# A change to a kernel

A Trainium2 kernel in raw Bass. Each change is traced through the code before it is run; then its result is given, and at the end why.

## The inputs

From the reference program:

~~~python
kernel_name = 'mk_gnn_preln_d1_gnn_r8_851e41'
_drawn_inputs = setup_inputs
def setup_inputs(seed: int=0):
    np.random.seed(seed)
    _w = jnp.asarray
    def _rec_inputs():
        import jax
        import jax.numpy as jnp
        _gk = jax.random.key(seed)
        x = -0.000202 + 1 * jax.random.normal(jax.random.fold_in(_gk, 1), (12500, 128), jnp.float32)
        src = jax.random.randint(jax.random.fold_in(_gk, 2), (200000,), 0, 12500, jnp.int32)
        dst = jnp.minimum((12500 * jax.random.uniform(jax.random.fold_in(_gk, 3), (200000,)) ** 2.0).astype(jnp.int32), 99999)
        _o = jnp.argsort(dst, stable=True)
        src = src[_o]
        dst = dst[_o]
        edge_attr_64 = 0.000155561 + 1.00019 * jax.random.normal(jax.random.fold_in(_gk, 11), (200000, 64), jnp.float32)
        return (x, src, dst, edge_attr_64)
    x, src, dst, edge_attr_64 = _rec_inputs()
    def _L0_gnn_setup():
        import jax, jax.numpy as jnp
        import numpy as np
        N_NODES, N_EDGES = (6250, 75000)
        NODE_DIM, EDGE_DIM = (128, 64)
        H, HD = (4, 32)
        key = jax.random.key(seed)
        k = jax.random.split(key, 6)
        node_features = jax.random.normal(k[0], (N_NODES, NODE_DIM), jnp.float32)
        edge_indices = jax.random.randint(k[1], (2, N_EDGES), 0, N_NODES, jnp.int32)
        edge_features = jax.random.normal(k[2], (N_EDGES, EDGE_DIM), jnp.float32)
        W_node = jax.random.normal(k[3], (H * HD, NODE_DIM), jnp.float32) / np.sqrt(NODE_DIM).astype(np.float32)
        W_edge = jax.random.normal(k[4], (H * HD, EDGE_DIM), jnp.float32) / np.sqrt(EDGE_DIM).astype(np.float32)
        a = jax.random.normal(k[5], (H, 3 * HD), jnp.float32)
        return {'node_features': node_features, 'edge_indices': edge_indices, 'edge_features': edge_features, 'W_node': W_node, 'W_edge': W_edge, 'a': a}
    _L0_gnn_all = _L0_gnn_setup()
    _L0_gnn_in = {k: v for k, v in _L0_gnn_all.items() if k in ('W_node', 'W_edge', 'a')}
    del _L0_gnn_all
    return {'x': x, 'src': src, 'dst': dst, 'edge_attr_64': edge_attr_64, 'L0_gnn_W_node': _L0_gnn_in['W_node'], 'L0_gnn_W_edge': _L0_gnn_in['W_edge'], 'L0_gnn_a': _L0_gnn_in['a']}
def setup_inputs(seed=0):
    import zlib
    import numpy as np
    out = dict(_drawn_inputs(seed))
    spreads = {}
    factors = {}
    for name, (base, spread) in spreads.items():
        noise = np.random.default_rng([zlib.crc32(name.encode()), seed]).standard_normal(out[name].shape)
        drawn = base * np.exp(spread * noise) if base else spread * noise
        out[name] = jnp.asarray(drawn.astype(out[name].dtype))
    for name, factor in factors.items():
        out[name] = (out[name] * factor).astype(out[name].dtype)
    return out
~~~

## The kernel

This version passes the check below. Parts that the changes do not touch are left out, as marked.

~~~python
import concourse.bass as bass
from concourse import mybir
from contextlib import ExitStack
N_NODES, N_EDGES, NODE_DIM, EDGE_DIM = 12500, 200000, 128, 64
HEADS, HD = 4, 32
P = 128
N_BLOCKS = -(-N_NODES // P)
N_TILES = -(-N_EDGES // P)
TB = -(-(N_TILES + N_BLOCKS - 1) // P)
NS = TB * P
G = 32
GS = G // 2
NG = NS // G
HG = HEADS * G
C = 32
NTG = -(-N_TILES // G)
AHEAD = 3
ROW = NODE_DIM + HEADS
HC = HD + 1
ACC = HEADS * HC
PAD_DST = 1 << 20
NODE_GROUP = 7
N_NODE_GROUPS = N_BLOCKS // NODE_GROUP
EPS = 1e-5
def gat_kernel(nc, x, src, dst, ea, w_node, w_edge, a, out):
    f32, bf16, i32 = mybir.dt.float32, mybir.dt.bfloat16, mybir.dt.int32
    ALU = mybir.AluOpType
    ACT = mybir.ActivationFunctionType
    X = mybir.AxisListType.X
    ds = bass.ds
    table = nc.dram_tensor("node_table", [N_BLOCKS * P, ROW], f32, kind="Internal").ap()
    edge_rows = nc.dram_tensor("edge_scores", [NTG * P, P], f32, kind="Internal").ap()
    flags = nc.dram_tensor("chunk_flags", [NG, 2, P], f32, kind="Internal").ap()
    ctx = ExitStack()
    with ctx:
        def sb(name, shape, dt):
            return ctx.enter_context(nc.sbuf_tensor(name, shape, dt))
        def pb(name, shape, dt=f32):
            return ctx.enter_context(nc.psum_tensor(name, shape, dt))
        def sem(name):
            return ctx.enter_context(nc.semaphore(name))
# ... lines 42 to 46 left out
        onehot = sb("onehot", [P, 3, 3, P], f32)
        onehot_t = sb("onehot_t", [P, GS, P], bf16)
        eattr = sb("eattr", [P, 2, 4, 4 * P], f32)
        edge_out = sb("edge_out", [G, 2, 4 * P], f32)
        edge_t = sb("edge_t", [P, 2, P], f32)
        edge_idx = sb("edge_idx", [P, NG], i32)
        src_i = sb("src_i", [P, NS], i32)
        rel_s = sb("rel_s", [P, NS], bf16)
        last_s = sb("last_s", [P, NS], f32)
# ... lines 56 to 59 left out
        ident = sb("ident", [P, P], f32)
        ident_b = sb("ident_b", [P, P], bf16)
        iota = sb("iota", [P, 2 * P], f32)
        pcol = sb("pcol", [P, 1], f32)
# ... lines 64 to 72 left out
        tgt_slot = sb("tgt_slot", [P, 3 * HEADS, G], bf16)
        te, zs, z, arg_t, arg, enm, lastex, m = (sb(n, [P, HG], f32) for n in ("te", "zs", "z", "arg_t", "arg", "enm", "lastex", "m"))
# ... lines 75 to 77 left out
        rmax, rm1, mx, from_first, from_last = (sb(n, [P, HG], f32) for n in ("rmax", "rm1", "mx", "from_first", "from_last"))
        ends = sb("ends", [P, 2, C], f32)
        ends_t, ends_back, cols = (sb(n, [P, 2 * C], f32) for n in ("ends_t", "ends_back", "cols"))
# ... lines 81 to 85 left out
        bank = [pb(f"bank{i}", [P, 512]) for i in range(6)]
        ps_oht = pb("ps_oht", [P, GS, P], bf16)
        def v3(t, cols):
            return t.rearrange("p (a c) -> p a c", c=cols)
# ... lines 90 to 99 left out
        of_flat = onehot[:, :, :, :].rearrange("p a s r -> p (a s r)")
# ... lines 101 to 109 left out
        tile_s, tile_here = t_b, t_c
        i_firstkey, key_t = oh_flat[:, 0:NS], oh_flat[:, NS:2 * NS]
        with ExitStack() as stage:
            def ssem(name):
                return stage.enter_context(nc.semaphore(name))
            def ssb(name, shape, dt):
                return stage.enter_context(nc.sbuf_tensor(name, shape, dt))
# ... lines 117 to 123 left out
            chunk_keys = ot_flat[0:C, 0:4 * P].rearrange("p (e b x) -> p e b x", e=2, b=2)
            prev_keys = ot_flat[0:C, 4 * P:6 * P].rearrange("p (b x) -> p b x", b=2)
            one_key = ot_flat[0:C, 6 * P:8 * P].rearrange("p (b x) -> p b x", b=2)
            here, group_tile, part, row_no, pos = (of_flat[:, (6 * P + 64 * n):(6 * P + 64 * n) + w] for n, w in enumerate((G, NG, NG, NG, G)))
            pos_sum, quarter = of_flat[:, 6 * P + 320:6 * P + 321], of_flat[:, 6 * P + 321:6 * P + 322]
            chunk_flags = of_flat[0:C, 2 * P:6 * P].rearrange("p (b e x) -> p b e x", b=2, e=2)
            s_w, s_ints, s_amat0, s_a = ssem("weights_loaded"), ssem("ints_loaded"), ssem("a_zeroed"), ssem("a_loaded")
            s_prev, s_next, s_prev_free = ssem("prev_loaded"), ssem("next_loaded"), ssem("other_ints_free")
# ... lines 132 to 136 left out
            def tiles(n):
                return dst[n:n + NS * P].rearrange("(k q p) -> q k p", q=P, p=P)
            with nc.Block() as block:
                @block.sync
                def _(sp):
                    sp.dma_start(v3(i_dst, P), tiles(1)).then_inc(s_ints, 16)
                    sp.dma_start(v3(i_src, P), src.rearrange("(k q p) -> q k p", q=P, p=P)).then_inc(s_ints, 16)
                    sp.dma_start(v3(i_other, P), tiles(0)).then_inc(s_prev, 16)
                    sp.dma_start(wn[:, :], w_node).then_inc(s_w, 16)
                    for j in range(2):
                        sp.dma_start(we2[:, j, :], w_edge).then_inc(s_w, 16)
                    sp.wait_ge(s_amat0, 1)
                    for h in range(HEADS):
                        sp.dma_start(a_mat[h * HD:(h + 1) * HD, h:3 * HEADS:HEADS],
                                     a[h, :].rearrange("(s d) -> d s", s=3),
                                     allow_slow_non_contiguous=True).then_inc(s_a, 16)
                    sp.wait_ge(s_prev_free, 1)
                    sp.dma_start(v3(i_other, P), tiles(2)).then_inc(s_next, 16)
                    sp.wait_ge(s_chunk, 1)
                    sp.dma_start(prev_keys[1:C, :, 0:1], chunk_keys[0:C - 1, 1, :, P - 1:P], allow_slow_non_contiguous=True).then_inc(s_prevkey, 16)
                    sp.dma_start(prev_keys[0:1, 1, 0:1], chunk_keys[C - 1:C, 1, 0, P - 1:P]).then_inc(s_prevkey, 16)
                    sp.wait_ge(s_flags, 1)
                    for b in range(2):
                        w = min(C, NG - b * C)
                        sp.dma_start(flags[b * C:b * C + w, :, :], chunk_flags[0:w, b, :, :]).then_inc(s_flags_out, 16)
                    sp.wait_ge(s_flags_out, 32)
                @block.gpsimd
                def _(pool):
                    pool.memset(ident[:, :], 0.0).then_inc(s_id0, 1)
                    pool.wait_ge(s_id0, 1)
                    pool.affine_select(out=ident[:, :], in_=ident[:, :], compare_op=ALU.not_equal, fill=1.0,
                                       base=0, pattern=[[-1, P]], channel_multiplier=1).then_inc(s_id, 1)
                    for n, (view, pattern, base_, mult) in enumerate((
                            (i_iota, [[1, 2 * P]], 0, 0), (i_iota[:, 0:1], [[1, 1]], 0, 1),
                            (i_iota[:, 0:TB], [[P, TB]], 0, 1), (i_iota[:, 0:TB], [[P, TB]], 0, 0))):
                        if n:
                            pool.wait_ge(s_iota_free, n)
                        pool.iota(view, pattern=pattern, base=base_, channel_multiplier=mult).then_inc(s_iota, 1)
                    pool.wait_ge(s_iota_free, 4)
                    pool.iota(block_s[:, :].bitcast(i32), pattern=[[1, NS]], base=0, channel_multiplier=0).then_inc(s_iota, 1)
                    pool.wait_ge(s_iota_free, 5)
                    pool.iota(v3(block_s[:, :].bitcast(i32), P), pattern=[[P * P, TB], [1, P]], base=0,
                              channel_multiplier=P).then_inc(s_iota, 1)
                @block.vector
                def _(dve):
                    step = [0]
                    def link(ins):
                        step[0] += 1
                        ins.then_inc(s_dve, 1)
                        dve.wait_ge(s_dve, step[0])
                    V = nc.vector
# ... lines 188 to 247 left out
                    for k in range(TB):
# ... lines 249 to 257 left out
                        V.tensor_copy(i_firstkey[:, c], bank[3][:, 0:P])
                        V.tensor_copy(tile_s[:, c], bank[3][:, P:2 * P]).then_inc(s_selfree, 1)
                    dve.wait_ge(s_selfree, 2 * TB)
                    link(V.tensor_scalar(block_1h[:, :], block_s[:, :], pcol[:, 0:1], None, ALU.is_equal))
                    link(V.tensor_scalar(block_row[:, :], block_s[0:1, :], float(N_BLOCKS), None, ALU.min))
                    link(V.scalar_tensor_tensor(out=slot_no[:, :], in0=block_s[:, :], scalar=-float(P), in1=i_firstkey,
                                                op0=ALU.mult, op1=ALU.add))
                    link(V.tensor_scalar(first_ind[:, :], slot_no[:, 0:NS:G], pcol[:, 0:1], None, ALU.is_equal))
                    link(V.reduce_sum(here, ident[:, :].rearrange("p (q s) -> p s q", s=G), X))
                    link(V.tensor_tensor(v3(tile_here, G), v3(tile_s, G), here.unsqueeze(1).broadcast_to((P, NG, G)), ALU.mult))
                    link(V.reduce_sum(group_tile, v3(tile_here, G), X))
                    link(V.tensor_copy(part.bitcast(i32), group_tile))
                    link(V.tensor_scalar(part.bitcast(i32), part.bitcast(i32), 3, None, ALU.logical_shift_right))
                    link(V.tensor_copy(row_no, part.bitcast(i32)))
                    link(V.scalar_tensor_tensor(out=part, in0=row_no, scalar=24.0, in1=group_tile, op0=ALU.mult, op1=ALU.add))
                    link(V.tensor_tensor(pos, here, iota[:, 0:G], ALU.mult))
                    link(V.reduce_sum(pos_sum, pos, X))
                    link(V.tensor_tensor(pos_sum, pcol[:, :], pos_sum, ALU.subtract))
                    link(V.tensor_scalar(quarter, pos_sum, 0.25, None, ALU.mult))
                    link(V.tensor_scalar(edge_idx[:, :], part, quarter, None, ALU.add))
                    link(V.transpose(key_t, key_s))
                    link(V.memset(end_keys, 0.0))
                    key_v = key_t.rearrange("p (b x) -> p b x", x=C)
# ... lines 281 to 301 left out
                def _(pe):
                    T = nc.tensor
# ... lines 304 to 323 left out
                    def bc(t):
                        return t.broadcast_to((P, P))
# ... lines 326 to 339 left out
        with ExitStack() as stage:
            def ssem(name):
                return stage.enter_context(nc.semaphore(name))
            def ssb(name, shape, dt):
                return stage.enter_context(nc.sbuf_tensor(name, shape, dt))
            W = NODE_GROUP
            WP = NODE_DIM + 2 * HEADS
            WD = W * NODE_DIM
# ... lines 348 to 360 left out
            def bcw(t):
                return t.unsqueeze(2).broadcast_to((P, W, NODE_DIM))
            def h_bank(n):
                return bank[2 + n // 3][:, (n % 3) * WP:(n % 3 + 1) * WP]
            with nc.Block() as block:
                @block.gpsimd
                def _(pool):
                    pool.memset(acc[:, :], 0.0).then_inc(s_acc0, 1)
                @block.sync
                def _(sp):
                    def load(g, q):
                        sp.dma_start(xg[:, q, :, :], x_g[g, :, :, :] if isinstance(g, int) else x_g[ds(g, 1), :, :, :].rearrange("g p i d -> (g p) i d")).then_inc(s_x[q], 16)
                    def store(g, q):
                        sp.dma_start(tab_g[g, :, :, :] if isinstance(g, int) else tab_g[ds(g, 1), :, :, :].rearrange("g p i d -> (g p) i d"), rows[:, q, :, :]).then_inc(s_rows[q], 16)
                    load(0, 0)
                    load(1, 1)
                    for g in range(N_NODE_GROUPS):
                        if g + 2 < N_NODE_GROUPS:
                            sp.wait_ge(s["centered"], g + 1)
                            load(g + 2, g % 2)
                        if g:
                            sp.wait_ge(s["rows1"], g)
                            store(g - 1, (g - 1) % 2)
                    sp.wait_ge(s["rows1"], N_NODE_GROUPS)
                    store(N_NODE_GROUPS - 1, (N_NODE_GROUPS - 1) % 2)
                    for q in range(2):
                        sp.wait_ge(s_rows[q], 16 * (N_NODE_GROUPS // 2))
                @block.vector
                def _(dve):
                    V = nc.vector
# ... lines 391 to 445 left out
                def _(act):
                    S = nc.scalar
                    def square(g):
                        act.wait_ge(s["centered"], g + 1)
                        if g:
                            act.wait_ge(s["varsum"], g)
                        S.activation(sq[:, :, :], xc[g % 2], ACT.Square).then_inc(s["squared"], 1)
                    square(0)
                    for g in range(N_NODE_GROUPS):
                        act.wait_ge(s["var"], g + 1)
                        S.activation(st[:, 4, :], st[:, 3, :], ACT.Sqrt).then_inc(s["std"], 1)
                        if g + 1 < N_NODE_GROUPS:
                            square(g + 1)
                        act.wait_ge(s["hn_t_ps"], g + 1)
                        if g:
                            act.wait_ge(s["h_ps"], g)
                        S.activation(hn_t[:, 0:4 * P], bank[0][:, :], ACT.Relu)
                        S.activation(hn_t[:, 4 * P:], bank[1][:, 0:3 * P], ACT.Relu).then_inc(s["hn_t"], 1)
                @block.tensor
                def _(pe):
                    T = nc.tensor
                    for g in range(N_NODE_GROUPS):
                        pe.wait_ge(s["hn"], g + 1)
                        if g:
                            pe.wait_ge(s["hn_t"], g)
                        for n in range(W):
                            last = T.transpose(bank[n // 4][:, (n % 4) * P:(n % 4 + 1) * P], hn[:, n, :], ident[:, :])
                        last.then_inc(s["hn_t_ps"], 1)
                        pe.wait_ge(s["hn_t"], g + 1)
                        if g:
                            pe.wait_ge(s["tgt"], g)
                        for n in range(W):
                            last = T.matmul(h_bank(n), hn_t[:, n * P:(n + 1) * P], w_proj[:, :], start=True, stop=True)
                        last.then_inc(s["h_ps"], 1)
                    pe.wait_ge(s_split, 5)
                    for c in range(3 * HEADS):
                        last = T.transpose(ps_oht[0:N_BLOCKS, c, :], tgt_parts[:, c // HEADS, :, c % HEADS], ident_b[:, :])
                    last.then_inc(s_ttps, 1)
        E_BANK, SLOT_BANK, WORK_BANK = bank[0], bank[1], bank[5]
        SUM_BANK = bank[2:5]
        ps_te, ps_drop = E_BANK[:, 0:3 * HG], E_BANK[:, 3 * HG:3 * HG + HEADS]
        ps_edge = SLOT_BANK[0:G, :]
        ps_tgt_slot = SLOT_BANK[:, 0:3 * HEADS * G]
        ps_iota, ps_ex, ps_att, ps_fmax = (WORK_BANK[:, n * P:(n + 1) * P] for n in range(4))
        with ExitStack() as stage:
            def ssem(name):
                return stage.enter_context(nc.semaphore(name))
            s_ea = [ssem(f"eattr_loaded{q}") for q in range(2)]
            s_er = [ssem(f"edge_scores_stored{q}") for q in range(2)]
            s_et = [ssem(f"edge_scores_gathered{q}") for q in range(2)]
            s_fl = [ssem(f"flags_loaded{r}") for r in range(2)]
            s_g = [ssem(f"rows_gathered{q}") for q in range(4)]
            names = ("te zs edge_ps edge_out onehot oht_ps oht tgt_slot_ps tgt_slot scores_ps iota z att att_t fwd rmax ends ends_t ends_row "
                     "fcont mfwd mbase mrun cfirst ends_back cols keys keys_t same first_eq last_eq from_first rm1 from_last mx m arg_t arg "
                     "ex enm drop drop_diag drop_ps carry alpha scaled lastex vals_h vals cast sum_ps added").split()
            s = {n: ssem(n) for n in names}
# ... lines 502 to 506 left out
                def __add__(self, d):
                    return Group(self.n + d)
            BATCHES = [list(range(t, min(t + 3, GS))) for t in range(0, GS, 3)]
            NB = len(BATCHES)
            ENDS = [b[-1] + 1 for b in BATCHES]
            def done_slots(g, a, b):
                return g.n * G + a * GS + (ENDS[b] if b >= 0 else ENDS[b] - GS)
            def iterations(eng, start, body, finish):
                start(Group(0))
                for n in range(NG):
                    body(Group(n), n > 0, n + 1 < NG, n + 2 < NG)
                finish(Group(NG - 1))
            with nc.Block() as block:
                @block.sync
                def _(sp):
                    def load_flags(g):
                        if g.n >= 2:
                            sp.wait_ge(s["cfirst"], g.n - 1)
                        sp.dma_start(flag_row[:, g.r, :, 0:P], flags[ds(g.n, 1), :, :].broadcast_to((HEADS, 2, P))).then_inc(s_fl[g.r], 16)
                    def load_edges(t):
                        if t >= 2:
                            sp.wait_ge(s["edge_ps"], t - 1)
                        sp.dma_start(eattr[:, t % 2, :, :].rearrange("p c n -> p (c n)"), ea[t * P:(t + 1) * P, :]).then_inc(s_ea[t % 2], 16)
                    def store_edges(t):
                        sp.wait_ge(s["edge_out"], t + 1)
                        rows = edge_rows[t * P:(t + 1) * P, :].rearrange("(i j) (h e) -> (j h) i e", j=8, h=HEADS)
                        sp.dma_start(rows, edge_out[:, t % 2, :].rearrange("p (i e) -> p i e", e=C)).then_inc(s_er[t % 2], 16)
                    def start(g):
                        load_edges(0)
                        load_edges(1)
                        for t in range(AHEAD):
                            store_edges(t)
                            load_edges(t + 2)
                    def body(g, prev, nxt, second):
                        load_flags(g)
                        t = g.n + AHEAD
                        if t < NTG:
                            store_edges(t)
                        if t + 2 < NTG:
                            load_edges(t + 2)
                    iterations(sp, start, body, lambda g: None)
                @block.gpsimd
                def _(pool):
                    def gather_edges(g):
                        for t in (min(g.n, NTG - 1), min(g.n, NTG - 1) - 1):
                            if t >= 0:
                                pool.wait_ge(s_er[t % 2], 16 * (t // 2 + 1))
                        nc.gpsimd.indirect_dma_start(
                            out=edge_t[:, g.r, :], out_offset=None, in_=edge_rows[0:min(g.n + 1, NTG) * P, :],
                            in_offset=bass.IndirectOffsetOnAxis(ap=edge_idx[:, g.n:g.n + 1], axis=0)).then_inc(s_et[g.r], 16)
                    def body(g, prev, nxt, second):
                        for a in range(2):
                            if g.n >= 2:
                                pool.wait_ge(s["vals"], g.n * 2 + a - 3)
                            for j in range(GS):
                                if a == 1 and j == GS // 2:
                                    gather_edges(g)
                                nc.gpsimd.indirect_dma_start(
                                    out=gath[:, g.r, a * GS + j, :], out_offset=None, in_=table,
                                    in_offset=bass.IndirectOffsetOnAxis(ap=src_i[:, g.n * G + a * GS + j:g.n * G + a * GS + j + 1], axis=0)).then_inc(s_g[2 * g.r + a], 16)
                    iterations(pool, lambda g: None, body, lambda g: None)
                @block.tensor
                def _(pe):
                    T = nc.tensor
                    def slot_targets(g):
                        if not g.first:
                            pe.wait_ge(s["tgt_slot"], g.n)
                            pe.wait_ge(s["edge_out"], min(g.n + AHEAD - 1, NTG))
                        for c in range(3 * HEADS):
                            last = T.matmul(ps_tgt_slot[:, c * G:(c + 1) * G], tgt_t[0:N_BLOCKS, c, :],
                                            block_1h[0:N_BLOCKS, ds(g.n * G, G)], start=True, stop=True)
                        last.then_inc(s["tgt_slot_ps"], 1)
                    def edge_scores(t, targets_copied):
                        pe.wait_ge(s["tgt_slot"], targets_copied)
                        if t:
                            pe.wait_ge(s["edge_out"], t)
                        pe.wait_ge(s_ea[t % 2], 16 * (t // 2 + 1))
                        for c in range(4):
                            last = T.matmul(ps_edge, w_eatt[:, c, :], eattr[:, t % 2, c, :], start=(c == 0), stop=(c == 3))
                        last.then_inc(s["edge_ps"], 1)
                    def onehot_transposes(g, a):
                        pe.wait_ge(s["onehot"], g.n * 2 + a + 1)
                        if not (g.first and a == 0):
                            pe.wait_ge(s["oht"], g.n * 2 + a)
                        for j in range(GS):
                            last = T.transpose(ps_oht[:, j, :], onehot_b[:, g.r, a * GS + j, :], ident_b[:, :])
                        last.then_inc(s["oht_ps"], 1)
                    def target_parts(g, a):
                        pe.wait_ge(s["oht"], g.n * 2 + a + 1)
                        if a == 0:
                            pe.wait_ge(s["tgt_slot"], g.n + 1)
                            if not g.first:
                                pe.wait_ge(s["te"], g.n)
                            if g.n >= 2:
                                pe.wait_ge(s["alpha"], g.n - 1)
                        for j in range(GS):
                            slot = a * GS + j
                            last = T.matmul(ps_te[:, 3 * HEADS * slot:3 * HEADS * (slot + 1)], onehot_t[:, j, :], tgt_slot[:, :, slot],
                                            start=True, stop=True)
                        if a == 1:
                            last.then_inc(s["scores_ps"], 1)
# ... lines 608 to 610 left out
                    def sums(g, a, batches):
                        for b in batches:
                            if b == 0:
                                pe.wait_ge(s["vals"], g.n * 2 + a + 1)
                            pe.wait_ge(s["cast"], g.n * (2 * NB) + (a * NB + b + 1))
                            if not (g.first and a == 0 and b < 3):
                                pe.wait_ge(s["added"], done_slots(g, a, b - 3))
                            for j in BATCHES[b]:
                                last = T.matmul(SUM_BANK[b % 3][:, (j % 3) * ACC:(j % 3 + 1) * ACC], onehot[:, b % 3, j % 3, :],
                                                vals[:, j, :], start=True, stop=True)
                            last.then_inc(s["sum_ps"], 1)
                    def start(g):
                        slot_targets(g)
                        edge_scores(0, 1)
                        edge_scores(1, 1)
                        onehot_transposes(g, 0)
                        target_parts(g, 0)
                        onehot_transposes(g, 1)
                        target_parts(g, 1)
                        edge_scores(2, 1)
                        slot_targets(g + 1)
                    def body(g, prev, nxt, second):
                        if prev:
                            sums(g + -1, 1, range(3))
                        if nxt:
                            onehot_transposes(g + 1, 0)
                        if g.n + AHEAD < NTG:
                            edge_scores(g.n + AHEAD, g.n + 2)
                        if nxt:
                            target_parts(g + 1, 0)
                        if prev:
                            sums(g + -1, 1, range(3, NB))
                        spread_drop(g)
                        if nxt:
                            onehot_transposes(g + 1, 1)
                        sums(g, 0, range(3))
                        if nxt:
                            target_parts(g + 1, 1)
                        if second:
                            slot_targets(g + 2)
                        sums(g, 0, range(3, NB))
                    iterations(pe, start, body, lambda g: sums(g, 1, range(NB)))
                @block.scalar
                def _(act):
                    S = nc.scalar
                    def edge_scores_out(t):
                        act.wait_ge(s["edge_ps"], t + 1)
                        if t >= 2:
                            act.wait_ge(s_er[t % 2], 16 * (t // 2))
                        S.copy(edge_out[:, t % 2, :], ps_edge).then_inc(s["edge_out"], 1)
                    def targets_out(g):
                        act.wait_ge(s["tgt_slot_ps"], g.n + 1)
                        S.copy(tgt_slot[:, :, :].rearrange("p c s -> p (c s)"), ps_tgt_slot).then_inc(s["tgt_slot"], 1)
                    def onehot_out(g, a):
                        act.wait_ge(s["oht_ps"], g.n * 2 + a + 1)
                        S.copy(onehot_t[:, :, :], ps_oht[:, :, :]).then_inc(s["oht"], 1)
                    def casts(g, a, batches):
                        if 0 in batches:
                            act.wait_ge(s["onehot"], g.n * 2 + a + 1)
                        for b in batches:
                            if not (g.first and a == 0 and b < 3):
                                act.wait_ge(s["sum_ps"], g.n * (2 * NB) + (a * NB + b - 2))
                            j, w = BATCHES[b][0], len(BATCHES[b])
                            S.copy(onehot[:, b % 3, 0:w, :], onehot_b[:, g.r, a * GS + j:a * GS + j + w, :]).then_inc(s["cast"], 1)
                    def exponentials(g):
                        act.wait_ge(s["arg"], g.n + 1)
                        S.activation(ps_ex, arg[:, :], ACT.Exp).then_inc(s["ex"], 1)
                        act.wait_ge(s["m"], g.n + 1)
                        S.activation(enm[:, :], m[:, :], ACT.Exp, scale=-1.0).then_inc(s["enm"], 1)
                    def rescale_factor(g):
                        act.wait_ge(s["drop_ps"], g.n + 1)
                        if not g.first:
                            act.wait_ge(s["scaled"], g.n)
                        S.activation(alpha[:, :], ps_drop, ACT.Exp, scale=first_ind[:, ds(g.n, 1)]).then_inc(s["alpha"], 1)
                    def start(g):
                        targets_out(g)
                        edge_scores_out(0)
                        edge_scores_out(1)
                        onehot_out(g, 0)
                        onehot_out(g, 1)
                        edge_scores_out(2)
                        targets_out(g + 1)
                    def body(g, prev, nxt, second):
                        if prev:
                            casts(g + -1, 1, range(3))
                        if nxt:
                            onehot_out(g + 1, 0)
                        if g.n + AHEAD < NTG:
                            edge_scores_out(g.n + AHEAD)
                        if prev:
                            casts(g + -1, 1, range(3, NB))
                        exponentials(g)
                        casts(g, 0, range(3))
                        rescale_factor(g)
                        if nxt:
                            onehot_out(g + 1, 1)
                        casts(g, 0, range(3, NB))
                        if second:
                            targets_out(g + 2)
                    iterations(act, start, body, lambda g: casts(g, 1, range(NB)))
                @block.vector
                def _(dve):
                    V = nc.vector
                    def by_head(t, inner):
                        return t.rearrange("p (h e) -> p h e", e=inner)
                    def slots(g):
                        return ds(g.n * G, G)
# ... lines 718 to 732 left out
                    def scores(g):
                        dve.wait_ge(s["scores_ps"], g.n + 1)
                        V.tensor_reduce(te[:, :].rearrange("p (h s) -> p h s", h=HEADS), ps_te.rearrange("p (s q h) -> p h s q", q=3, h=HEADS),
                                        X, ALU.add).then_inc(s["te"], 1)
                        dve.wait_ge(s["te"], g.n + 1)
                        for a in range(2):
                            dve.wait_ge(s_g[2 * g.r + a], (g.use + 1) * (16 * GS))
                        V.tensor_tensor(zs[:, :].rearrange("p (h s) -> p h s", h=HEADS), gath[:, g.r, :, NODE_DIM:ROW].rearrange("p s h -> p h s"),
                                        te[:, :].rearrange("p (h s) -> p h s", h=HEADS), ALU.add).then_inc(s["zs"], 1)
                        dve.wait_ge(s["zs"], g.n + 1)
                        V.transpose(ps_att, zs[:, :]).then_inc(s["att_t"], 1)
                        dve.wait_ge(s["att_t"], g.n + 1)
                        dve.wait_ge(s_et[g.r], g.use * 16 + 16)
                        V.tensor_tensor(z[:, :], ps_att, edge_t[:, g.r, :], ALU.add).then_inc(s["z"], 1)
                        dve.wait_ge(s["z"], g.n + 1)
                        V.scalar_tensor_tensor(out=ps_att, in0=z[:, :], scalar=0.2, in1=z[:, :], op0=ALU.mult, op1=ALU.max).then_inc(s["att"], 1)
                    def run_maxima(g):
                        dve.wait_ge(s["att"], g.n + 1)
                        dve.wait_ge(s["same"], g.n + 1)
                        V.tensor_tensor_scan(ps_fmax, same[:, 0:P], ps_att, 0.0, ALU.mult, ALU.max).then_inc(s["fwd"], 1)
                        dve.wait_ge(s["fwd"], g.n + 1)
                        V.tensor_tensor_scan(rmax[:, ::-1], same[:, P:0:-1], ps_fmax[:, ::-1], 0.0, ALU.mult, ALU.max).then_inc(s["rmax"], 1)
                    def chunk_ends(g):
                        dve.wait_ge(s["rmax"], g.n + 1)
                        V.tensor_copy(ends[:, :, 0:HEADS], by_head(rmax[:, :], C)[:, :, 0:C:C - 1].rearrange("p h e -> p e h")).then_inc(s["ends"], 1)
                        dve.wait_ge(s["ends"], g.n + 1)
# ... lines 759 to 812 left out
                    def half_of(t, a):
                        return t.rearrange("p (h s) -> p s h", h=HEADS)[:, a * GS:(a + 1) * GS, :]
# ... lines 815 to 856 left out
                    def start(g):
                        V.tensor_copy(ps_iota, iota[:, 0:P]).then_inc(s["iota"], 1)
                        make_onehot(g, 0)
                        make_onehot(g, 1)
                        make_onehot(g + 1, 0)
                        key_flags(g)
                    def body(g, prev, nxt, second):
                        scores(g)
                        run_maxima(g)
                        chunk_ends(g)
                        chunk_chain(g)
                        chunk_back(g)
                        drop_and_carry(g)
                        maxima(g)
                        if prev:
                            adds(g + -1, 1)
                        last_edges(g)
                        weighted_rows(g, 0)
                        if nxt:
                            make_onehot(g + 1, 1)
                            key_flags(g + 1)
                        adds(g, 0)
                        if second:
                            make_onehot(g + 2, 0)
                        weighted_rows(g, 1)
                    iterations(dve, start, body, lambda g: adds(g, 1))
        with ExitStack() as stage:
            def ssem(name):
                return stage.enter_context(nc.semaphore(name))
            def ssb(name, shape, dt):
                return stage.enter_context(nc.sbuf_tensor(name, shape, dt))
            W = 2 * NODE_GROUP
# ... lines 889 to 895 left out
            with nc.Block() as block:
                @block.sync
                def _(sp):
                    for g in range(n_out):
                        if g >= 2:
                            sp.wait_ge(s_y, g - 1)
                        sp.dma_start(xo[:, g % 2, :, :], x_g[g, :, :, :]).then_inc(s_x[g % 2], 16)
                @block.scalar
                def _(act):
                    for g in range(n_out):
                        act.wait_ge(s_y, g + 1)
                        act.dma_start(out_g[g, :, :, :], yo[:, g % 2, :, :]).then_inc(s_out[g % 2], 16)
                    for q in range(2):
                        act.wait_ge(s_out[q], 16 * len(range(q, n_out, 2)))
                @block.vector
                def _(dve):
                    V = nc.vector
                    for g in range(n_out):
                        q = g % 2
                        a4 = acc_b[:, g * W:(g + 1) * W, :].rearrange("p b (h c) -> p (b h) c", h=HEADS)
                        V.tensor_scalar(den[:, 0, :], a4[:, :, HD], 0.0, None, ALU.is_equal).then_inc(s_e, 1)
                        dve.wait_ge(s_e, g + 1)
                        V.tensor_tensor(den[:, 1, :], a4[:, :, HD], den[:, 0, :], ALU.add).then_inc(s_d, 1)
                        dve.wait_ge(s_d, g + 1)
                        V.reciprocal(den[:, 0, :], den[:, 1, :]).then_inc(s_r, 1)
                        dve.wait_ge(s_r, g + 1)
                        if g >= 2:
                            dve.wait_ge(s_out[q], 16 * (g // 2))
                        y3 = yo[:, q, :, :].rearrange("p b (h c) -> p (b h) c", h=HEADS)
                        V.tensor_tensor(y3, a4[:, :, 0:HD], den[:, 0, :].unsqueeze(2).broadcast_to((P, W * HEADS, HD)), ALU.mult).then_inc(s_m, 1)
                        dve.wait_ge(s_m, g + 1)
                        dve.wait_ge(s_x[q], 16 * (g // 2 + 1))
                        V.tensor_tensor(yo[:, q, :, :], yo[:, q, :, :], xo[:, q, :, :], ALU.add).then_inc(s_y, 1)
def kernel(**inputs):
# ... lines 930 to 946 left out
    args = [nc.dram_tensor(n, v.shape, mybir.dt.from_np(v.dtype), kind="ExternalInput").ap() for n, v in arrays.items()]
    out = nc.dram_tensor("out_dram", (N_BLOCKS * P, NODE_DIM), mybir.dt.float32, kind="ExternalOutput").ap()
# ... lines 949 to 952 left out
~~~

## The check

Each version is built for the chip and then run in the instruction-level simulator with its race detector on. The run must end, and the outputs must be finite and agree with the reference within bounds. A version can fail by a data race, a semaphore race, a deadlock, NaN or inf, wrong values, a read of memory that it has not written, or a refusal by the build. The simulator fills memory that was never written with NaN and refuses most reads of bytes that still belong to an earlier tile.

## Change 1, to the kernel above

~~~diff
--- before.py
+++ after.py
@@ -14,7 +14,9 @@
 HG = HEADS * G
 C = 32
 NTG = -(-N_TILES // G)
-AHEAD = 3
+AHEAD = 6
+NCH = TB
+CG = P // G
 ROW = NODE_DIM + HEADS
 HC = HD + 1
 ACC = HEADS * HC
@@ -29,7 +31,7 @@
     X = mybir.AxisListType.X
     ds = bass.ds
     table = nc.dram_tensor("node_table", [N_BLOCKS * P, ROW], f32, kind="Internal").ap()
-    edge_rows = nc.dram_tensor("edge_scores", [NTG * P, P], f32, kind="Internal").ap()
+    edge_rows = nc.dram_tensor("edge_scores", [NTG * G, HEADS * P], f32, kind="Internal").ap()
     flags = nc.dram_tensor("chunk_flags", [NG, 2, P], f32, kind="Internal").ap()
     ctx = ExitStack()
     with ctx:
@@ -48,8 +50,9 @@
         onehot_t = sb("onehot_t", [P, GS, P], bf16)
         eattr = sb("eattr", [P, 2, 4, 4 * P], f32)
         edge_out = sb("edge_out", [G, 2, 4 * P], f32)
-        edge_t = sb("edge_t", [P, 2, P], f32)
-        edge_idx = sb("edge_idx", [P, NG], i32)
+        edge_s = sb("edge_s", [P, HEADS, P], f32)
+        edge_t = sb("edge_t", [P, 2, HEADS, P], f32)
+        edge_idx = sb("edge_idx", [P, NCH], i32)
         src_i = sb("src_i", [P, NS], i32)
         rel_s = sb("rel_s", [P, NS], bf16)
         last_s = sb("last_s", [P, NS], f32)
@@ -124,8 +127,6 @@
             chunk_keys = ot_flat[0:C, 0:4 * P].rearrange("p (e b x) -> p e b x", e=2, b=2)
             prev_keys = ot_flat[0:C, 4 * P:6 * P].rearrange("p (b x) -> p b x", b=2)
             one_key = ot_flat[0:C, 6 * P:8 * P].rearrange("p (b x) -> p b x", b=2)
-            here, group_tile, part, row_no, pos = (of_flat[:, (6 * P + 64 * n):(6 * P + 64 * n) + w] for n, w in enumerate((G, NG, NG, NG, G)))
-            pos_sum, quarter = of_flat[:, 6 * P + 320:6 * P + 321], of_flat[:, 6 * P + 321:6 * P + 322]
             chunk_flags = of_flat[0:C, 2 * P:6 * P].rearrange("p (b e x) -> p b e x", b=2, e=2)
             s_w, s_ints, s_amat0, s_a = ssem("weights_loaded"), ssem("ints_loaded"), ssem("a_zeroed"), ssem("a_loaded")
             s_prev, s_next, s_prev_free = ssem("prev_loaded"), ssem("next_loaded"), ssem("other_ints_free")
@@ -263,18 +264,9 @@
                     link(V.scalar_tensor_tensor(out=slot_no[:, :], in0=block_s[:, :], scalar=-float(P), in1=i_firstkey,
                                                 op0=ALU.mult, op1=ALU.add))
                     link(V.tensor_scalar(first_ind[:, :], slot_no[:, 0:NS:G], pcol[:, 0:1], None, ALU.is_equal))
-                    link(V.reduce_sum(here, ident[:, :].rearrange("p (q s) -> p s q", s=G), X))
-                    link(V.tensor_tensor(v3(tile_here, G), v3(tile_s, G), here.unsqueeze(1).broadcast_to((P, NG, G)), ALU.mult))
-                    link(V.reduce_sum(group_tile, v3(tile_here, G), X))
-                    link(V.tensor_copy(part.bitcast(i32), group_tile))
-                    link(V.tensor_scalar(part.bitcast(i32), part.bitcast(i32), 3, None, ALU.logical_shift_right))
-                    link(V.tensor_copy(row_no, part.bitcast(i32)))
-                    link(V.scalar_tensor_tensor(out=part, in0=row_no, scalar=24.0, in1=group_tile, op0=ALU.mult, op1=ALU.add))
-                    link(V.tensor_tensor(pos, here, iota[:, 0:G], ALU.mult))
-                    link(V.reduce_sum(pos_sum, pos, X))
-                    link(V.tensor_tensor(pos_sum, pcol[:, :], pos_sum, ALU.subtract))
-                    link(V.tensor_scalar(quarter, pos_sum, 0.25, None, ALU.mult))
-                    link(V.tensor_scalar(edge_idx[:, :], part, quarter, None, ALU.add))
+                    link(V.tensor_tensor(v3(tile_here, P), v3(tile_s, P), ident[:, :].unsqueeze(1).broadcast_to((P, TB, P)), ALU.mult))
+                    link(V.reduce_sum(s1, v3(tile_here, P), X))
+                    link(V.tensor_copy(edge_idx[:, :], s1))
                     link(V.transpose(key_t, key_s))
                     link(V.memset(end_keys, 0.0))
                     key_v = key_t.rearrange("p (b x) -> p b x", x=C)
@@ -485,6 +477,7 @@
         SUM_BANK = bank[2:5]
         ps_te, ps_drop = E_BANK[:, 0:3 * HG], E_BANK[:, 3 * HG:3 * HG + HEADS]
         ps_edge = SLOT_BANK[0:G, :]
+        ps_turned = SLOT_BANK[:, :].rearrange("p (h s) -> p h s", h=HEADS)
         ps_tgt_slot = SLOT_BANK[:, 0:3 * HEADS * G]
         ps_iota, ps_ex, ps_att, ps_fmax = (WORK_BANK[:, n * P:(n + 1) * P] for n in range(4))
         with ExitStack() as stage:
@@ -492,10 +485,10 @@
                 return stage.enter_context(nc.semaphore(name))
             s_ea = [ssem(f"eattr_loaded{q}") for q in range(2)]
             s_er = [ssem(f"edge_scores_stored{q}") for q in range(2)]
-            s_et = [ssem(f"edge_scores_gathered{q}") for q in range(2)]
+            s_et = ssem("edge_scores_gathered")
             s_fl = [ssem(f"flags_loaded{r}") for r in range(2)]
             s_g = [ssem(f"rows_gathered{q}") for q in range(4)]
-            names = ("te zs edge_ps edge_out onehot oht_ps oht tgt_slot_ps tgt_slot scores_ps iota z att att_t fwd rmax ends ends_t ends_row "
+            names = ("te zs edge_ps edge_out edge_turned edge_t onehot oht_ps oht tgt_slot_ps tgt_slot scores_ps iota z lrelu att fwd rmax ends ends_t ends_row "
                      "fcont mfwd mbase mrun cfirst ends_back cols keys keys_t same first_eq last_eq from_first rm1 from_last mx m arg_t arg "
                      "ex enm drop drop_diag drop_ps carry alpha scaled lastex vals_h vals cast sum_ps added").split()
             s = {n: ssem(n) for n in names}
@@ -529,8 +522,8 @@
                         sp.dma_start(eattr[:, t % 2, :, :].rearrange("p c n -> p (c n)"), ea[t * P:(t + 1) * P, :]).then_inc(s_ea[t % 2], 16)
                     def store_edges(t):
                         sp.wait_ge(s["edge_out"], t + 1)
-                        rows = edge_rows[t * P:(t + 1) * P, :].rearrange("(i j) (h e) -> (j h) i e", j=8, h=HEADS)
-                        sp.dma_start(rows, edge_out[:, t % 2, :].rearrange("p (i e) -> p i e", e=C)).then_inc(s_er[t % 2], 16)
+                        rows = edge_rows[t * G:(t + 1) * G, :].rearrange("(i j) (h e) -> (j h) i e", j=8, h=HEADS)
+                        sp.dma_start(rows, edge_out[:, t % 2, :].rearrange("p (i e) -> p i e", e=P)).then_inc(s_er[t % 2], 16)
                     def start(g):
                         load_edges(0)
                         load_edges(1)
@@ -547,23 +540,25 @@
                     iterations(sp, start, body, lambda g: None)
                 @block.gpsimd
                 def _(pool):
-                    def gather_edges(g):
-                        for t in (min(g.n, NTG - 1), min(g.n, NTG - 1) - 1):
-                            if t >= 0:
-                                pool.wait_ge(s_er[t % 2], 16 * (t // 2 + 1))
+                    def gather_edges(c):
+                        t = min(CG * (c + 1), NTG) - 1
+                        for done in (t, t - 1):
+                            pool.wait_ge(s_er[done % 2], 16 * (done // 2 + 1))
+                        if c:
+                            pool.wait_ge(s["edge_turned"], c)
                         nc.gpsimd.indirect_dma_start(
-                            out=edge_t[:, g.r, :], out_offset=None, in_=edge_rows[0:min(g.n + 1, NTG) * P, :],
-                            in_offset=bass.IndirectOffsetOnAxis(ap=edge_idx[:, g.n:g.n + 1], axis=0)).then_inc(s_et[g.r], 16)
+                            out=edge_s[:, :, :].rearrange("p h e -> p (h e)"), out_offset=None, in_=edge_rows[0:(t + 1) * G, :],
+                            in_offset=bass.IndirectOffsetOnAxis(ap=edge_idx[:, c:c + 1], axis=0)).then_inc(s_et, 16)
                     def body(g, prev, nxt, second):
                         for a in range(2):
                             if g.n >= 2:
                                 pool.wait_ge(s["vals"], g.n * 2 + a - 3)
                             for j in range(GS):
-                                if a == 1 and j == GS // 2:
-                                    gather_edges(g)
                                 nc.gpsimd.indirect_dma_start(
                                     out=gath[:, g.r, a * GS + j, :], out_offset=None, in_=table,
                                     in_offset=bass.IndirectOffsetOnAxis(ap=src_i[:, g.n * G + a * GS + j:g.n * G + a * GS + j + 1], axis=0)).then_inc(s_g[2 * g.r + a], 16)
+                        if g.n % CG == 0:
+                            gather_edges(g.n // CG)
                     iterations(pool, lambda g: None, body, lambda g: None)
                 @block.tensor
                 def _(pe):
@@ -572,18 +567,28 @@
                         if not g.first:
                             pe.wait_ge(s["tgt_slot"], g.n)
                             pe.wait_ge(s["edge_out"], min(g.n + AHEAD - 1, NTG))
+                            pe.wait_ge(s["edge_t"], (g.n - 2) // CG + 1)
                         for c in range(3 * HEADS):
                             last = T.matmul(ps_tgt_slot[:, c * G:(c + 1) * G], tgt_t[0:N_BLOCKS, c, :],
                                             block_1h[0:N_BLOCKS, ds(g.n * G, G)], start=True, stop=True)
                         last.then_inc(s["tgt_slot_ps"], 1)
-                    def edge_scores(t, targets_copied):
+                    def edge_scores(t, targets_copied, turned_copied):
                         pe.wait_ge(s["tgt_slot"], targets_copied)
+                        if turned_copied:
+                            pe.wait_ge(s["edge_t"], turned_copied)
                         if t:
                             pe.wait_ge(s["edge_out"], t)
                         pe.wait_ge(s_ea[t % 2], 16 * (t // 2 + 1))
                         for c in range(4):
                             last = T.matmul(ps_edge, w_eatt[:, c, :], eattr[:, t % 2, c, :], start=(c == 0), stop=(c == 3))
                         last.then_inc(s["edge_ps"], 1)
+                    def turn_edges(c, targets_copied):
+                        pe.wait_ge(s["tgt_slot"], targets_copied)
+                        pe.wait_ge(s["edge_out"], min(CG * c + AHEAD, NTG))
+                        pe.wait_ge(s_et, 16 * (c + 1))
+                        for h in range(HEADS):
+                            last = T.transpose(ps_turned[:, h, :], edge_s[:, h, :], ident[:, :])
+                        last.then_inc(s["edge_turned"], 1)
                     def onehot_transposes(g, a):
                         pe.wait_ge(s["onehot"], g.n * 2 + a + 1)
                         if not (g.first and a == 0):
@@ -621,13 +626,15 @@
                             last.then_inc(s["sum_ps"], 1)
                     def start(g):
                         slot_targets(g)
-                        edge_scores(0, 1)
-                        edge_scores(1, 1)
+                        for t in range(AHEAD - 2):
+                            edge_scores(t, 1, 0)
                         onehot_transposes(g, 0)
                         target_parts(g, 0)
                         onehot_transposes(g, 1)
                         target_parts(g, 1)
-                        edge_scores(2, 1)
+                        for t in range(AHEAD - 2, AHEAD):
+                            edge_scores(t, 1, 0)
+                        turn_edges(0, 1)
                         slot_targets(g + 1)
                     def body(g, prev, nxt, second):
                         if prev:
@@ -635,7 +642,7 @@
                         if nxt:
                             onehot_transposes(g + 1, 0)
                         if g.n + AHEAD < NTG:
-                            edge_scores(g.n + AHEAD, g.n + 2)
+                            edge_scores(g.n + AHEAD, g.n + 2, g.n // CG + 1)
                         if nxt:
                             target_parts(g + 1, 0)
                         if prev:
@@ -648,6 +655,8 @@
                             target_parts(g + 1, 1)
                         if second:
                             slot_targets(g + 2)
+                        if nxt and (g.n + 1) % CG == 0:
+                            turn_edges((g.n + 1) // CG, min(g.n + 3, NG))
                         sums(g, 0, range(3, NB))
                     iterations(pe, start, body, lambda g: sums(g, 1, range(NB)))
                 @block.scalar
@@ -661,6 +670,11 @@
                     def targets_out(g):
                         act.wait_ge(s["tgt_slot_ps"], g.n + 1)
                         S.copy(tgt_slot[:, :, :].rearrange("p c s -> p (c s)"), ps_tgt_slot).then_inc(s["tgt_slot"], 1)
+                    def turned_out(c):
+                        act.wait_ge(s["edge_turned"], c + 1)
+                        if c >= 2:
+                            act.wait_ge(s["z"], CG * (c - 1))
+                        S.copy(edge_t[:, c % 2, :, :], ps_turned).then_inc(s["edge_t"], 1)
                     def onehot_out(g, a):
                         act.wait_ge(s["oht_ps"], g.n * 2 + a + 1)
                         S.copy(onehot_t[:, :, :], ps_oht[:, :, :]).then_inc(s["oht"], 1)
@@ -684,11 +698,13 @@
                         S.activation(alpha[:, :], ps_drop, ACT.Exp, scale=first_ind[:, ds(g.n, 1)]).then_inc(s["alpha"], 1)
                     def start(g):
                         targets_out(g)
-                        edge_scores_out(0)
-                        edge_scores_out(1)
+                        for t in range(AHEAD - 2):
+                            edge_scores_out(t)
                         onehot_out(g, 0)
                         onehot_out(g, 1)
-                        edge_scores_out(2)
+                        for t in range(AHEAD - 2, AHEAD):
+                            edge_scores_out(t)
+                        turned_out(0)
                         targets_out(g + 1)
                     def body(g, prev, nxt, second):
                         if prev:
@@ -704,9 +720,11 @@
                         rescale_factor(g)
                         if nxt:
                             onehot_out(g + 1, 1)
-                        casts(g, 0, range(3, NB))
                         if second:
                             targets_out(g + 2)
+                        if nxt and (g.n + 1) % CG == 0:
+                            turned_out((g.n + 1) // CG)
+                        casts(g, 0, range(3, NB))
                     iterations(act, start, body, lambda g: casts(g, 1, range(NB)))
                 @block.vector
                 def _(dve):
@@ -740,12 +758,13 @@
                         V.tensor_tensor(zs[:, :].rearrange("p (h s) -> p h s", h=HEADS), gath[:, g.r, :, NODE_DIM:ROW].rearrange("p s h -> p h s"),
                                         te[:, :].rearrange("p (h s) -> p h s", h=HEADS), ALU.add).then_inc(s["zs"], 1)
                         dve.wait_ge(s["zs"], g.n + 1)
-                        V.transpose(ps_att, zs[:, :]).then_inc(s["att_t"], 1)
-                        dve.wait_ge(s["att_t"], g.n + 1)
-                        dve.wait_ge(s_et[g.r], g.use * 16 + 16)
-                        V.tensor_tensor(z[:, :], ps_att, edge_t[:, g.r, :], ALU.add).then_inc(s["z"], 1)
+                        dve.wait_ge(s["edge_t"], g.n // CG + 1)
+                        V.tensor_tensor(z[:, :].rearrange("p (h s) -> p h s", h=HEADS), zs[:, :].rearrange("p (h s) -> p h s", h=HEADS),
+                                        edge_t[:, g.n // CG % 2, :, g.n % CG * G:(g.n % CG + 1) * G], ALU.add).then_inc(s["z"], 1)
                         dve.wait_ge(s["z"], g.n + 1)
-                        V.scalar_tensor_tensor(out=ps_att, in0=z[:, :], scalar=0.2, in1=z[:, :], op0=ALU.mult, op1=ALU.max).then_inc(s["att"], 1)
+                        V.scalar_tensor_tensor(out=zs[:, :], in0=z[:, :], scalar=0.2, in1=z[:, :], op0=ALU.mult, op1=ALU.max).then_inc(s["lrelu"], 1)
+                        dve.wait_ge(s["lrelu"], g.n + 1)
+                        V.transpose(ps_att, zs[:, :]).then_inc(s["att"], 1)
                     def run_maxima(g):
                         dve.wait_ge(s["att"], g.n + 1)
                         dve.wait_ge(s["same"], g.n + 1)
~~~

### Trace

1. Diff in order.
   - Constants: `AHEAD` 3→6, new `NCH = TB`, `CG = P // G`.
   - `edge_rows` becomes [NTG*G, 512]. `edge_s` is added, `edge_t` becomes [P,2,4,P] and `edge_idx` becomes [P,NCH].
   - The setup index chain becomes three DVE operations through `tile_here` and `s1`.
   - `ps_turned` is a third view of bank 1. `s_et` becomes one semaphore. `edge_turned`, `edge_t` and `lrelu` are added, and `att_t` is removed.
   - `store_edges` and `gather_edges` are reshaped.
   - PE gets `turn_edges` and extra `edge_t` waits. ACT gets `turned_out` and a reordered tail. DVE `scores` is reordered.

2. Constants by hand: N_BLOCKS = 98, N_TILES = 1563, TB = ceil(1660/128) = 13, NS = 1664, NG = 52, NTG = 49, CG = 4, NCH = 13. Thus `edge_rows` is [1568, 512].

3. Does the new row layout hold the same numbers? The old gather row was 32*(T//8) + 8*hb + T%8, so tile T, head h, edge q sat in `edge_out[(T%8, h), ((T%32)//8)*128 + q]`. The new store uses `"(i j) (h e) -> (j h) i e"` with i = 4 and e = 128. It puts partition (j,h), column i*128+e at row 32t+8i+j = T, column h*128+e. Strides 512 and 128 merge for (j h). Same element.

4. `edge_idx[p, c]` becomes tile_s[p, 128c+p], picked by the identity. The old code read tile_s[p, 32g + p%32] at every p, so tile_s is alike on all partitions. The definition of `s1` is in left-out lines; nothing is concluded from it.

5. Can a gather reach past its window? A slot number is its tile plus a non-negative block count, so chunk c has tiles below 128(c+1). The window is min(4(c+1),49)*32 rows: 128 for c=0, 896 for c=6, 1568 for c=12. The highest tile is 1562. Inside.

6. Are those rows stored by then? For c=0, t = 3: the waits are `s_er[1]` ≥ 32 and `s_er[0]` ≥ 32. Could tile 5's store fill in for tile 3's? `edge_scores_out(5)` first waits `s_er[1]` ≥ 32, so store 5 is issued only after 1 and 3 have landed. At c=12, t = 48: `s_er[0]` ≥ 400 and `s_er[1]` ≥ 384, exactly 25 and 24 stores. No ambiguity.

7. `edge_s` reuse: gather c waits `s["edge_turned"]` ≥ c, and `turn_edges` increments that on its last transpose. The Trainium skill's tensor-engine page says MATMULs complete in program order, so all four reads are over.

8. `edge_t` reuse: `turned_out(c)` waits `s["z"]` ≥ 4(c-1). For c=2 that is 4, meaning groups 0..3, the last readers of slot 0, are done. DVE `scores` waits `s["edge_t"]` ≥ g//4+1. Both directions are covered.

9. DVE `scores`: z reads zs after `zs`, the leaky step overwrites zs after `z`, and the transpose reads it after `lrelu`. The old transposed edge operand paired blockwise with ps_att, so adding before transposing gives equal values. Hidden uses of z are left out; no guess.

10. Bank 1 now has three tenants, `ps_edge`, `ps_tgt_slot` and `ps_turned`, all written by PE and read by ACT. Each PE write must wait until ACT has read the previous tenant. For `turn_edges(c)` in body(4c-1) with c=1, g=3: tgt_slot ≥ 6 equals the slot targets issued through group 5; edge_out ≥ 10 equals the edges issued through 9. At c=12: min(50,52) = 50 for tgt_slot and 49 for edge_out, both equal to the counts issued. Both predecessors are closed.

11. `edge_scores(g+6, g+2, g//4+1)`: in body(0) it needs tgt_slot ≥ 2 and edge_t ≥ 1. In body(4), edge_t ≥ 2, and the turn of body(3) is the second. It matches.

12. `slot_targets(G)` waits `s["edge_t"]` ≥ `(g.n - 2) // CG + 1`. Does this always cover the turns issued before it? From body(g), G = g+2 gives g//4+1: G=2 gives 1, G=5 gives 1 (body 3, before its turn), G=6 gives 2, G=51 gives 13. All match. But `start` also calls `slot_targets(g + 1)`, so G=1: (1-2)//4 is -1 under floor division, and the wait is ≥ 0, met at once.

13. Which turns precede that call? The PE `start` reads `turn_edges(0, 1)` and then `slot_targets(g + 1)`. The first writes all 512 columns of bank 1 on 128 partitions. The second writes `SLOT_BANK[:, 0:384]` on 128 partitions. ACT reads the whole bank in `turned_out(0)`, after `edge_turned` ≥ 1.

14. Does another wait in `slot_targets(1)` cover the read? `s["tgt_slot"]` ≥ 1 was met by `targets_out(0)`, the first ACT operation. `s["edge_out"]` ≥ min(1+5,49) = 6 was already demanded by `turn_edges(0, 1)` itself. ACT runs `edge_scores_out(5)` before `turned_out(0)`, so neither value says anything about the later copy. The matmul operands `tgt_t` and `block_1h` are from earlier stages. Nothing orders PE's overwrite after ACT's read.

15. What happens there: the transposes finish, ACT starts copying bank 1, and PE at once starts twelve matmuls into the same bank and quadrants. The Trainium skill's PSUM page says a TensorE write and a ScalarE access to one bank and quadrant at once raise a collision that the hardware does not arbitrate.

16. Could a hang come before it? To reach it, PE needs s_et ≥ 16: gather 0 follows 32 unblocked table gathers and stores 2 and 3. Edge scores 4 and 5 need loads 4 and 5, which wait edge_ps ≥ 3 and 4, supplied in order. It is reached. Later, gather c needs vals ≥ 8c-2, i.e. group 4c-2, whose PE work precedes the turn in body(4c-1). No cycle appears.

17. SBUF grows by about 5 KiB per partition; a total cannot be formed. The f32 transposes write f32 PSUM, at most one bank, and the ACT copy lies in legal memories.

18. Weighing: the unordered overwrite of `ps_turned` by `slot_targets(1)` is present on every schedule, in the third stage's start. Wrong edge scores for groups 0..3 might follow, but the detector should see the access pair first. The forecast is a data race in PSUM bank 1 between PE and ACT.

Verdict before the run: it fails with a data race (chance of passing: 4 in 100).

### Result

The version failed with a data race.

~~~text
PsumBankConflict: PSUM bank conflict (core 0): Activation READ(bank1) and the earlier PE WRITE(bank1) both use PSUM bank 1, partitions 0-31, and nothing orders them: the earlier instruction is PE instruction #529 and engine Activation is only synchronized with PE instructions through #517.
Prior Instruction I-7156 :  PE Matmult out=[dt.float32@bank1_set+352:[[512, 128], [1, 32]]] in=[dt.bfloat16@block_1h_set+32:[[1664, 98], [1, 32]], dt.bfloat16@tgt_t_set+1408:[[1536, 98], [1, 128]]] start_tensor_calc=True stop_tensor_calc=True tile_size=(128, 128) tile_position=(0, 0)  update:S[tgt_slot_ps]++1
Current Instruction I-15199 : ACT TensorCopy wait:S[edge_turned]>=1 out=[dt.float32@edge_t_set:[[1024, 128], [1, 512]]] in=[dt.float32@bank1_set:[[512, 128], [1, 512]]]  update:S[edge_t]++1
~~~

## Trying a fix

Steps 12 to 15 found this fault: PE #529, the `tgt_slot_ps` matmul at column 352 of `bank1`, is the last of `slot_targets(1)`, while I-15199 is `turned_out(0)`. For group 1 the `edge_t` threshold is 0; it must be 1, with later thresholds kept.

~~~diff
--- before.py
+++ after.py
@@ -568,5 +568,5 @@
                             pe.wait_ge(s["tgt_slot"], g.n)
                             pe.wait_ge(s["edge_out"], min(g.n + AHEAD - 1, NTG))
-                            pe.wait_ge(s["edge_t"], (g.n - 2) // CG + 1)
+                            pe.wait_ge(s["edge_t"], max(g.n - 2, 0) // CG + 1)
                         for c in range(3 * HEADS):
                             last = T.matmul(ps_tgt_slot[:, c * G:(c + 1) * G], tgt_t[0:N_BLOCKS, c, :],
~~~

`slot_targets(1)` now waits for `edge_t` ≥ 1, which `turned_out(0)` supplies. ACT runs that copy before `targets_out(1)`, and it needs only the transposes PE has already issued, so no cycle forms. Groups 2 to 51 keep their thresholds, and the other bank 1 waits match the issued counts. What remains is a fault in later groups or wrong values through left-out uses of `s1` and `z`; a pass is likely. Chance of passing: 88 in 100.

The patched version passed the check.

The pass confirms the cause and shows no second fault behind it, for the simulator's schedule; the patched version was not run on a chip. The patch cures the fault: group 1's matmuls now wait for ACT's copy, and the other calls keep their thresholds. It gives up the overlap of those matmuls with that copy, which was never safe, and nothing of the change. The printed code shows no other place to mend.

## Why change 1 failed

The deciding rule is that a TensorE write and a ScalarE read must not use one PSUM bank and quadrant unless something orders them. It is in the message and on the Trainium skill's PSUM page. By that page the two accesses can collide on a chip, and by the printed columns the matmuls can overwrite heads 0 to 2 before the copy has read them; neither was tried on a chip.

In the earlier passing kernel bank 1 had only two tenants in this stage, both covered for this call by `tgt_slot` ≥ 1 and `edge_out` ≥ 3.

The trace in hindsight. The verdict before the run was right. Steps 12 to 14 decided it, and they hold: the floor division at group 1, and the two other waits that say nothing about `turned_out(0)`. Step 15 named the pair and bank that the message reports. In step 4, "alike on all partitions" does not follow from the read that it cites, which uses only four partitions of each column of `tile_s`; the new pick reads one of those four, so it needs no more than that.

The patched version's pass settles, for the simulator, the open points left in step 4 (`s1` is defined in left-out lines), step 9 (unseen uses of `z`), step 16 (no hang) and step 17 (space). Growth recounts as 2048 + 3072 - 156 = 4964 bytes per partition. The trace named no second fault.

To carry over. When a buffer gains another tenant, evaluate each computed wait count that guards it for every call, those in the prologue included: here floor division of a negative number made the count 0, a wait that holds nothing.
